# A change to a kernel

A Trainium2 kernel in raw Bass. Each change is traced through the code before it is run; then its result is given, and at the end why.

## The inputs

From the reference program:

~~~python
kernel_name = 'mk_vit_tower_d1_tok_img1024_r4_2f1231'
~~~

The reference program's inputs, by name, type and shape:

~~~text
x: float32 [16, 3, 96, 96]
L0_tok_W: float32 [256, 768]
L0_tok_b: float32 [256]
L0_tok_cls_token: float32 [1, 1, 256]
L0_tok_pos_embedding: float32 [1, 37, 256]
L0_attn_Wq: float32 [256, 1024]
L0_attn_Wk: float32 [256, 512]
L0_attn_Wv: float32 [256, 512]
L0_attn_Wo: float32 [1024, 256]
L0_ffn_shared_up: float32 [2, 128, 256]
L0_ffn_shared_down: float32 [2, 256, 128]
L0_ffn_routed_up: float32 [16, 128, 256]
L0_ffn_routed_down: float32 [16, 256, 128]
L0_ffn_router_w: float32 [16, 256]
~~~

## The kernel

This version passes the check below. Parts that the changes do not touch are left out, as marked.

~~~python
from contextlib import ExitStack
import concourse.bass as bass
from concourse import mybir
F32 = mybir.dt.float32
F32R = mybir.dt.float32r
BF16 = mybir.dt.bfloat16
ALU = mybir.AluOpType
ACT = mybir.ActivationFunctionType
AX_X = mybir.AxisListType.X
P = 128
IMAGES, PATCHES, TOKENS = 16, 36, 37
HALVES = 2
HT = IMAGES // HALVES * TOKENS
T = IMAGES * TOKENS
GROUPS = (3, 3, 2)
NG = HALVES * len(GROUPS)
GN = [g * TOKENS for g in GROUPS] * HALVES
G0 = [sum(GN[:g]) for g in range(NG)]
GMAX = max(GN)
TILES = -(-T // P)
TN = [min(P, T - i * P) for i in range(TILES)]
HID = 256
KH = HID // P
KP = 3 * 16 * 16 // P
D = 128
NH, NKV = 8, 4
ROPED = NH + NKV
QUAD = 4
NSHARED, NROUTED, TOPK = 2, 16, 4
NEXP = NSHARED + NROUTED
EXPW = KH * P + HID
SPLIT_RING = 4
WARM_UPS = 6
EARLY = 3
ACT_RING = 8
PADS = 4
MASKED = -1.0e30
EPS = 1e-5
QKV = (NH + 2 * NKV) * D
CHUNK = 512
SPANS = ((0, 2 * P), (2 * P, T))
SPAN = max(z - a for a, z in SPANS)
PIECES = ((0, 1), (2, 3), (4,))
NP = len(PIECES)
Y_BANKS = 4
SCALE = float(D) ** -0.5
def build(nc, xT, wpT, aux_w, aux_sel, w_qkv, w_o, w_ffn, w_r, cos_t, sin_t, ident_in, mask_in, out):
    outer = ExitStack()
    with outer:
        def sb(name, shape, dt=F32, scope=outer):
            return scope.enter_context(nc.sbuf_tensor(name, shape, dt))
        def sem(name):
            return outer.enter_context(nc.semaphore(name))
        aux_sb = sb("aux_sb", [P, HID])
        aux_parts = sb("aux_parts", [P, HID], F32R)
        aux_high = sb("aux_high", [P, HID], F32R)
        auxs_sb = sb("auxs_sb", [P, TOKENS])
        aux_pick = sb("aux_pick", [P, T], F32R)
        ident = sb("ident", [P, P])
        zeros = sb("zeros", [P, CHUNK], BF16)
        ident_b = sb("ident_b", [P, P], BF16)
        mask_f = sb("mask_f", [GMAX, GMAX])
        mask_b = sb("mask_b", [GMAX, QUAD, GMAX], BF16)
        cos_sb = sb("cos_sb", [P, HT])
        sin_sb = sb("sin_sb", [P, HT])
        wo_hi = sb("wo_hi", [P, NH, HID], F32R)
        wo_lo = sb("wo_lo", [P, NH, HID], F32R)
        wr_sb = sb("wr_sb", [P, KH, NROUTED])
        h = sb("h", [P, TILES, HID])
        hn = sb("hn", [P, 2, HID])
        hnT = sb("hnT", [P, KH, T])
        hnT_hi = sb("hnT_hi", [P, KH, T], F32R)
        hnT_lo = sb("hnT_lo", [P, KH, T], F32R)
        v_sb = sb("v_sb", [P, NG, NKV * D])
        stats = sb("stats", [P, 2 * TILES, 6])
        mv = sb("mv", [P, 2 * TILES, 2])
# ... lines 77 to 98 left out
        heads_lo = sb("heads_lo", [P, NH, T], F32R, late)
        att = ExitStack()
        wqkv_sb = sb("wqkv_sb", [P, KH, QKV], F32, att)
        wqkv_hi = sb("wqkv_hi", [P, KH, QKV], F32R, att)
        wqkv_lo = sb("wqkv_lo", [P, KH, QKV], F32R, att)
        qk = sb("qk", [P, ROPED, T], F32, att)
        swapped = sb("swapped", [P, 3, HT], F32, att)
        unsplit = ExitStack()
        wo_sb = sb("wo_sb", [P, NH, HID], F32, unsplit)
        unsplit.close()
        probs = sb("probs", [GMAX, 2, NH, GMAX], F32, att)
        probsT = sb("probsT", [GMAX, 2, NH, GMAX], F32, att)
        att.close()
        ffn = ExitStack()
        ffn_sb = sb("ffn_sb", [P, NEXP, EXPW], F32, ffn)
        exp_hi = sb("exp_hi", [P, SPLIT_RING, EXPW], F32R, ffn)
        exp_lo = sb("exp_lo", [P, SPLIT_RING, EXPW], F32R, ffn)
        act = sb("act", [P, ACT_RING, SPAN], F32, ffn)
        act_hi = sb("act_hi", [P, ACT_RING, SPAN], F32R, ffn)
        act_lo = sb("act_lo", [P, ACT_RING, SPAN], F32R, ffn)
        ffn.close()
        late.close()
        bank = [outer.enter_context(nc.psum_tensor(f"bank{n}", [P, CHUNK], F32)) for n in range(8)]
# ... lines 122 to 154 left out
        lo_made = sem("lo_made")
        qk_made = sem("qk_made")
        qk_swapped = sem("qk_swapped")
        qk_cos = sem("qk_cos")
        qk_sin = sem("qk_sin")
        qk_roped = sem("qk_roped")
# ... lines 161 to 197 left out
        EXPERT_LOADS = [(a, a + 3) for a in range(0, NEXP, 3)]
        OUT_STORES = [(0, 2), (2, 4), (4, TILES)]
        QKV_ORDER = (0, 2, 1, 3)
        ROPE_ORDER = [0, 8, 1, 2, 9, 3, 4, 10, 5, 6, 11, 7]
        def patches(i, k):
            if i < EARLY:
                a = (k * EARLY + i) * P
            else:
                a = KP * P * i + k * TN[i]
            return slice(a, a + TN[i])
        def load_chunk(queue, what, k):
            if what == "wp":
                queue.dma_start(wp_sb[:, k, :], wpT[:, k, :]).then_inc(l_wp[k], 16)
            else:
                early = slice(k * EARLY * P, (k + 1) * EARLY * P)
                queue.dma_start(x_sb[:, early], xT[:, early]).then_inc(l_x[k], 16)
        def token_bank(i):
            return bank[(0, 1, 6, 7, 0)[i]]
        def rope_unit(n):
            return n // ROPED, ROPE_ORDER[n % ROPED]
        def rope_bank(n):
            return 4 + n % 4 if n < ROPED else 4 + n % 2
        def rope_before(n):
            if n < ROPED:
                return n - 4 if n >= 4 else None
            return max(m for m in range(n) if rope_bank(m) == rope_bank(n))
        def tile(i):
            return slice(i * P, i * P + TN[i])
        def group(g):
            return slice(G0[g], G0[g] + GN[g])
        def half(b):
            return slice(b * HT, (b + 1) * HT)
        def tiles_with(t):
            return -(-t // P)
        def groups_with(t):
            return sum(G0[g] < t for g in range(NG))
        def quad(buf, g, c):
            return buf[0:GN[g], g % 2, QUAD * c:QUAD * c + QUAD, 0:GN[g]]
        def quad_bank(n, g, rows=None):
            return bank[n][0:rows or GN[g], 0:QUAD * GN[g]].rearrange("p (h t) -> p h t", h=QUAD)
        def per_head(buf, g, c):
            return buf[0:GN[g], g, QUAD * c:QUAD * c + QUAD].unsqueeze(2).broadcast_to([GN[g], QUAD, GN[g]])
        UNITS = [(e, b) for b in range(len(SPANS)) for e in range(SPLIT_RING)]
        UNITS += [(e, b) for e in range(SPLIT_RING, NEXP) for b in range(len(SPANS))]
        NU = len(UNITS)
        def span(b):
            return slice(*SPANS[b])
        def act_slot(e, b):
            return UNITS.index((e, b)) % ACT_RING
        def up_bank(u):
            return u % 4
        def drain(e, p):
            return NP * max(0, e - NSHARED + 1) + p
        def drained_by(u):
            e, b = UNITS[u]
            return drain(e, NP - 1 if b else 0) + 1
        ND = drain(NEXP - 1, NP - 1) + 1
        def turned_bank(n):
            return bank[(2 if n < TILES else 4) + n % TILES % 2]
        def y_bank(d):
            return bank[4 + d % Y_BANKS]
        block = outer.enter_context(nc.Block())
        @block.sync
        def _(sp):
            def load_projection(c):
                cs = slice(c * CHUNK, (c + 1) * CHUNK)
                sp.dma_start(wqkv_sb[:, :, cs], w_qkv[:, c, :, :]).then_inc(l_qkv[c], 16)
            for k in range(KP):
                load_chunk(sp, ("wp", "x")[k % 2], k)
            sp.dma_start(auxs_sb[:], aux_sel).then_inc(l_aux, 16)
            sp.dma_start(ident[:], ident_in).then_inc(l_const, 16)
            load_projection(QKV_ORDER[0])
            sp.dma_start(mask_f[:], mask_in).then_inc(l_const, 16)
            load_projection(QKV_ORDER[1])
            sp.dma_start(cos_sb[:], cos_t).then_inc(l_rope, 16)
            sp.dma_start(sin_sb[:], sin_t).then_inc(l_rope, 16)
            for c in QKV_ORDER[2:]:
                load_projection(c)
            sp.dma_start(wo_sb[:], w_o).then_inc(l_wo, 16)
            sp.dma_start(wr_sb[:], w_r).then_inc(l_wr, 16)
            sp.wait_ge(qk_made, HALVES * ROPED)
            sp.wait_ge(v_made, NG)
            for n, (a, z) in enumerate(EXPERT_LOADS):
                sp.dma_start(ffn_sb[:, a:z, :], w_ffn[:, a:z, :]).then_inc(l_ffn[n], 16)
            for n, (a, z) in enumerate(OUT_STORES):
                sp.wait_ge(y_added, ND - NP + n + 1)
                rows = TN[z - 1]
                sp.dma_start(out[a * P:(z - 1) * P + rows, :].rearrange("(i p) c -> p i c", p=rows),
                             h[0:rows, a:z, :]).then_inc(s_out, 16)
            sp.wait_ge(s_out, 16 * len(OUT_STORES))
        @block.gpsimd
        def _(pool):
            def qkv_low(n):
                c = QKV_ORDER[n]
                cs = slice(c * CHUNK, (c + 1) * CHUNK)
                pool.wait_ge(qkv_hi_made, n + 1)
                nc.gpsimd.tensor_tensor(wqkv_lo[:, :, cs], wqkv_sb[:, :, cs], wqkv_hi[:, :, cs].bitcast(F32),
                                        ALU.subtract).then_inc(qkv_lo_made, 1)
            def sine(n):
                if n == 0:
                    pool.wait_ge(l_rope, 32)
                pool.wait_ge(qk_swapped, n + 1)
                nc.gpsimd.tensor_tensor(swapped[:, n % 3, :], swapped[:, n % 3, :], sin_sb[:],
                                        ALU.mult).then_inc(qk_sin, 1)
            def normalise(g, c):
                pool.wait_ge(sc_exp, 2 * g + c + 1)
                pool.wait_ge(sc_inv, 2 * g + c + 1)
                nc.gpsimd.tensor_tensor(quad(probs, g, c), quad(probs, g, c), per_head(sinv, g, c),
                                        ALU.mult).then_inc(sc_norm, 1)
            def low_parts(e):
                pool.wait_ge(l_ffn[e // 3], 16)
                pool.wait_ge(exp_hi_made, e + 1)
                if e == 2:
                    pool.wait_ge(sc_made, 2 * NG)
                nc.gpsimd.tensor_tensor(exp_lo[:, e % SPLIT_RING, :], ffn_sb[:, e, :],
                                        exp_hi[:, e % SPLIT_RING, :].bitcast(F32),
                                        ALU.subtract).then_inc(exp_lo_made, 1)
            for n in range(0, 4):
                qkv_low(n)
            for n in range(0, 15):
                sine(n)
            normalise(0, 0)
            sine(15)
            normalise(0, 1)
            for n in range(16, 20):
                sine(n)
            normalise(1, 0)
            normalise(1, 1)
            sine(20)
            normalise(2, 0)
            for n in range(21, 24):
                sine(n)
            normalise(2, 1)
            normalise(3, 0)
            normalise(3, 1)
            for n in range(0, 3):
                low_parts(n)
            normalise(4, 0)
# ... lines 336 to 342 left out
        def _(act_e):
            for k in range(KP):
                load_chunk(act_e, ("x", "wp")[k % 2], k)
            act_e.dma_start(aux_sb[:], aux_w).then_inc(l_aux, 16)
            for i in range(EARLY, TILES):
                late_x = slice(KP * P * i, KP * (P * i + TN[i]))
                act_e.dma_start(x_sb[:, late_x], xT[:, late_x]).then_inc(l_later_x[i - EARLY], 16)
            def qkv_high(n):
                c = QKV_ORDER[n]
                cs = slice(c * CHUNK, (c + 1) * CHUNK)
                act_e.wait_ge(l_qkv[c], 16)
                nc.scalar.activation(wqkv_hi[:, :, cs], wqkv_sb[:, :, cs], ACT.Copy).then_inc(qkv_hi_made, 1)
            def keep_tokens(i):
                act_e.wait_ge(hn_made, i + 1)
                nc.scalar.activation(h[0:TN[i], i, :], token_bank(i)[0:TN[i], 0:HID], ACT.Copy).then_inc(h_kept, 1)
            def inv_std(n):
                r = slice(0, TN[n % TILES])
                act_e.wait_ge(vare_made, n + 1)
                nc.scalar.activation(lnv[r, n:n + 1], vare[r, n:n + 1], ACT.Ln, scale=-2.0).then_inc(ln_made, 1)
                act_e.wait_ge(ln_made, n + 1)
                nc.scalar.activation(y0[r, n:n + 1], lnv[r, n:n + 1], ACT.Exp, scale=-0.5).then_inc(y0_made, 1)
            def turned_high(n):
                i = n % TILES
                act_e.wait_ge(hnT_turned, n + 1)
                if n >= TILES:
                    act_e.wait_ge(qk_made, HALVES * ROPED)
                    act_e.wait_ge(v_made, NG)
                src = turned_bank(n)[:, 0:KH * TN[i]].rearrange("p (k t) -> p k t", k=KH)
                nc.scalar.activation(hnT_hi[:, :, tile(i)], src, ACT.Copy).then_inc(hi_made, 1)
            def keep_turned(n):
                i = n % TILES
                act_e.wait_ge(lo_made, n + 1)
                src = turned_bank(n)[:, 0:KH * TN[i]].rearrange("p (k t) -> p k t", k=KH)
                nc.scalar.activation(hnT[:, :, tile(i)], src, ACT.Copy).then_inc(hnT_kept, 1)
            def wo_high():
                act_e.wait_ge(l_wo, 16)
                nc.scalar.activation(wo_hi[:], wo_sb[:], ACT.Copy).then_inc(wo_hi_made, 1)
            def swap(n):
                act_e.wait_ge(qk_made, n + 1)
                if n >= 3:
                    act_e.wait_ge(qk_roped, n - 2)
                ps = bank[rope_bank(n)]
                nc.scalar.activation(swapped[0:64, n % 3, :], ps[64:128, 0:HT], ACT.Copy)
                nc.scalar.activation(swapped[64:128, n % 3, :], ps[0:64, 0:HT], ACT.Copy).then_inc(qk_swapped, 1)
            def keep_v(g):
                act_e.wait_ge(v_made, g + 1)
                nc.scalar.activation(v_sb[0:GN[g], g, :], bank[g % 2][0:GN[g], :], ACT.Copy).then_inc(v_kept, 1)
            def exps(g, c):
                act_e.wait_ge(sc_less, 2 * g + c + 1)
                nc.scalar.activation(quad(probs, g, c), quad(probs, g, c), ACT.Exp, scale=SCALE).then_inc(sc_exp, 1)
            def keep_pT(g, c):
                act_e.wait_ge(pT_turned, 2 * g + c + 1)
                if g >= 2:
                    act_e.wait_ge(pv_made, 2 * (g - 2) + c + 1)
                nc.scalar.activation(quad(probsT, g, c), quad_bank(6 + c, g), ACT.Copy).then_inc(pT_kept, 1)
            def heads_high(g, c):
                act_e.wait_ge(pv_made, 2 * g + c + 1)
                nc.scalar.activation(heads_hi[:, QUAD * c:QUAD * c + QUAD, group(g)], quad_bank(c, g, P),
                                     ACT.Copy).then_inc(pv_hi_kept, 1)
            def high_parts(e):
                act_e.wait_ge(l_ffn[e // 3], 16)
                if e >= SPLIT_RING:
                    act_e.wait_ge(y_made, drain(e - SPLIT_RING, NP - 1) + 1)
                nc.scalar.activation(exp_hi[:, e % SPLIT_RING, :], ffn_sb[:, e, :], ACT.Copy).then_inc(exp_hi_made, 1)
            def gelu(u):
                e, b = UNITS[u]
                r, n = u % ACT_RING, SPANS[b][1] - SPANS[b][0]
                act_e.wait_ge(up_made, u + 1)
                if u >= ACT_RING:
                    act_e.wait_ge(act_lo_made, u - ACT_RING + 1)
                nc.scalar.activation(act[:, r, 0:n], bank[up_bank(u)][:, 0:n], ACT.Gelu).then_inc(act_made, 1)
                if u >= ACT_RING:
                    act_e.wait_ge(y_made, drained_by(u - ACT_RING))
                nc.scalar.activation(act_hi[:, r, 0:n], bank[up_bank(u)][:, 0:n], ACT.Gelu).then_inc(act_hi_made, 1)
            def router_exp():
                act_e.wait_ge(r_less, 1)
                nc.scalar.activation(rexp[:, :, 0:NROUTED], rlog[:], ACT.Exp).then_inc(r_exp, 1)
            act_e.preload_act_table_set("natural_log_exp_and_others")
# ... lines 421 to 455 left out
            for n in range(12, 15):
                swap(n)
            exps(0, 1)
            swap(15)
            swap(16)
            keep_v(5)
            swap(17)
            swap(18)
            exps(1, 0)
            swap(19)
            keep_pT(0, 0)
            keep_pT(0, 1)
            exps(1, 1)
            exps(2, 0)
            swap(20)
            swap(21)
            exps(2, 1)
            heads_high(0, 0)
            heads_high(0, 1)
            keep_pT(1, 0)
            swap(22)
            swap(23)
            keep_pT(1, 1)
            heads_high(1, 0)
            heads_high(1, 1)
            high_parts(0)
            exps(3, 0)
            keep_pT(2, 0)
            exps(3, 1)
            exps(4, 0)
            for n in range(1, 4):
                high_parts(n)
# ... lines 488 to 554 left out
        def _(dve):
            def normed(n):
                i = n % TILES
                return token_bank(i)[0:TN[i], 0:HID] if n < TILES else h[0:TN[i], i, :]
# ... lines 559 to 586 left out
            def turned_low(n):
                i = n % TILES
                dve.wait_ge(hi_made, n + 1)
                src = turned_bank(n)[:, 0:KH * TN[i]].rearrange("p (k t) -> p k t", k=KH)
                nc.vector.tensor_tensor(hnT_lo[:, :, tile(i)], src, hnT_hi[:, :, tile(i)].bitcast(F32),
                                        ALU.subtract).then_inc(lo_made, 1)
            def cosine(n):
                b, head = rope_unit(n)
                if n == 0:
                    dve.wait_ge(l_rope, 32)
                dve.wait_ge(qk_swapped, n + 1)
                nc.vector.tensor_tensor(qk[:, head, half(b)], bank[rope_bank(n)][:, 0:HT], cos_sb[:],
                                        ALU.mult).then_inc(qk_cos, 1)
            def rope_add(n):
                b, head = rope_unit(n)
                dve.wait_ge(qk_cos, n + 1)
                dve.wait_ge(qk_sin, n + 1)
                nc.vector.tensor_tensor(qk[:, head, half(b)], qk[:, head, half(b)], swapped[:, n % 3, :],
                                        ALU.add).then_inc(qk_roped, 1)
            def rope(first, last):
                for n in range(first, last):
                    cosine(n)
                    if n > first:
                        rope_add(n - 1)
                rope_add(last - 1)
            def less_max(g, c):
                if g == 0 and c == 0:
                    dve.wait_ge(wo_lo_made, 1)
                dve.wait_ge(sc_made, 2 * g + c + 1)
                nc.vector.tensor_reduce(smax[0:GN[g], g, QUAD * c:QUAD * c + QUAD], quad_bank(2 + c, g),
                                        AX_X, ALU.max).then_inc(sc_max, 1)
                dve.wait_ge(sc_max, 2 * g + c + 1)
                if g >= 2:
                    dve.wait_ge(pT_turned, 2 * (g - 2) + c + 1)
                nc.vector.tensor_tensor(quad(probs, g, c), quad_bank(2 + c, g), per_head(smax, g, c),
                                        ALU.subtract).then_inc(sc_less, 1)
            def inv_sum(g, c):
                dve.wait_ge(sc_exp, 2 * g + c + 1)
                nc.vector.tensor_reduce(ssum[0:GN[g], g, QUAD * c:QUAD * c + QUAD], quad(probs, g, c),
                                        AX_X, ALU.add).then_inc(sc_sum, 1)
                dve.wait_ge(sc_sum, 2 * g + c + 1)
                nc.vector.reciprocal(sinv[0:GN[g], g, QUAD * c:QUAD * c + QUAD],
                                     ssum[0:GN[g], g, QUAD * c:QUAD * c + QUAD]).then_inc(sc_inv, 1)
            def heads_low(g, c):
                dve.wait_ge(pv_hi_kept, 2 * g + c + 1)
                hs = slice(QUAD * c, QUAD * c + QUAD)
                nc.vector.tensor_tensor(heads_lo[:, hs, group(g)], quad_bank(c, g, P),
                                        heads_hi[:, hs, group(g)].bitcast(F32), ALU.subtract).then_inc(pv_lo_kept, 1)
            def add_residual(i):
                dve.wait_ge(wo_made, i + 1)
                r = slice(0, TN[i])
                nc.vector.tensor_tensor(h[r, i, :], turned_bank(TILES + i)[r, 0:HID], h[r, i, :],
                                        ALU.add).then_inc(h_added, 1)
            per_expert = [P, TILES, NROUTED]
            def router_less_max():
                logits = bank[7][0:P, 0:TILES * NROUTED].rearrange("p (i r) -> p i r", i=TILES)
                dve.wait_ge(rl_made, TILES)
                nc.vector.tensor_reduce(rmax[:], logits, AX_X, ALU.max).then_inc(r_max, 1)
                nc.vector.memset(rexp[:, :, NROUTED:], -1.0).then_inc(r_pads, 1)
                dve.wait_ge(r_max, 1)
                nc.vector.tensor_tensor(rlog[:], logits, rmax[:].unsqueeze(2).broadcast_to(per_expert),
                                        ALU.subtract).then_inc(r_less, 1)
            def top_gates():
                dve.wait_ge(r_exp, 1)
                dve.wait_ge(r_pads, 1)
                for i in range(TILES):
                    nc.vector.max(rtop[:, i, :], rexp[:, i, :]).then_inc(r_top, 1)
                nc.vector.tensor_reduce(rsum[:], rexp[:, :, 0:NROUTED], AX_X, ALU.add).then_inc(r_sum, 1)
                dve.wait_ge(r_top, TILES)
# ... lines 656 to 668 left out
            def act_low(u):
                e, b = UNITS[u]
                r, n = u % ACT_RING, SPANS[b][1] - SPANS[b][0]
                dve.wait_ge(act_hi_made, u + 1)
                nc.vector.tensor_tensor(act_lo[:, r, 0:n], act[:, r, 0:n], act_hi[:, r, 0:n].bitcast(F32),
                                        ALU.subtract).then_inc(act_lo_made, 1)
# ... lines 675 to 693 left out
            def make_zeros():
                nc.vector.memset(zeros[:], 0.0).then_inc(zeros_made, 1)
            def split_added():
                dve.wait_ge(l_aux, 32)
                nc.vector.tensor_copy(aux_high[64:128, :], aux_sb[64:128, :]).then_inc(c_aux_high, 1)
                nc.vector.tensor_copy(aux_pick[:].rearrange("p (i t) -> p i t", t=TOKENS),
                                      auxs_sb[:].unsqueeze(1).broadcast_to([P, IMAGES, TOKENS])).then_inc(c_pick, 1)
                nc.vector.tensor_copy(aux_parts[0:64, :], aux_sb[0:64, :]).then_inc(c_aux, 1)
                dve.wait_ge(c_aux_high, 1)
                nc.vector.tensor_tensor(aux_parts[64:128, :], aux_sb[64:128, :], aux_high[64:128, :].bitcast(F32),
                                        ALU.subtract).then_inc(c_aux, 1)
            def constants(n):
                if n == 0:
                    dve.wait_ge(l_const, 32)
                    nc.vector.tensor_copy(ident_b[:], ident[:]).then_inc(c_made, 1)
                else:
                    nc.vector.tensor_copy(mask_b[:], mask_f[:].unsqueeze(1).broadcast_to([GMAX, QUAD, GMAX])).then_inc(c_made, 1)
            def wo_low():
                dve.wait_ge(wo_hi_made, 1)
                nc.vector.tensor_tensor(wo_lo[:], wo_sb[:], wo_hi[:].bitcast(F32), ALU.subtract).then_inc(wo_lo_made, 1)
            def zero_logits():
                dve.wait_ge(pT_kept, 2 * NG)
                nc.vector.memset(bank[7][0:P, 0:TILES * NROUTED], 0.0).then_inc(rl_zeroed, 1)
            make_zeros()
            split_added()
# ... lines 719 to 762 left out
            cosine(14)
            less_max(1, 0)
            rope_add(13)
            rope_add(14)
            inv_sum(0, 1)
            cosine(15)
            cosine(16)
            less_max(1, 1)
            rope_add(15)
            rope_add(16)
            cosine(17)
            less_max(2, 0)
            cosine(18)
            rope_add(17)
            rope_add(18)
            cosine(19)
            inv_sum(1, 0)
            rope_add(19)
            inv_sum(1, 1)
            less_max(2, 1)
            inv_sum(2, 0)
            cosine(20)
            cosine(21)
            less_max(3, 0)
            rope_add(20)
            rope_add(21)
            heads_low(0, 0)
            heads_low(0, 1)
            cosine(22)
            cosine(23)
            rope_add(22)
            rope_add(23)
            heads_low(1, 0)
            heads_low(1, 1)
            less_max(3, 1)
            less_max(4, 0)
            inv_sum(2, 1)
            inv_sum(3, 0)
            inv_sum(3, 1)
            add_residual(0)
            norm_stats(5)
            less_max(4, 1)
            heads_low(2, 0)
            less_max(5, 0)
            heads_low(2, 1)
            norm_apply(5)
# ... lines 809 to 914 left out
        def _(pe):
            def three(ps, pairs, more=False):
                for n, (a_hi, a_lo, b_hi, b_lo) in enumerate(pairs):
                    for m, (a, b) in enumerate(((a_hi, b_hi), (a_hi, b_lo), (a_lo, b_hi))):
                        last = nc.tensor.matmul(ps, a, b, start=(n == 0 and m == 0),
                                                stop=(n == len(pairs) - 1 and m == 2 and not more))
                return last
            def warm_up():
                pe.wait_ge(zeros_made, 1)
                for _ in range(WARM_UPS):
                    nc.tensor.matmul(bank[7][:], zeros[:, 0:P], zeros[:], start=True, stop=True)
            def tokens_early(k):
                pe.wait_ge(l_wp[k], 16)
                pe.wait_ge(l_x[k], 16)
                for i in range(EARLY):
                    nc.tensor.matmul(token_bank(i)[:, 0:HID], x_sb[:, patches(i, k)], wp_sb[:, k, :], start=(k == 0),
                                     stop=False)
            def tokens(i):
                pe.wait_ge(l_later_x[i - EARLY], 16)
                if i == TILES - 1:
                    pe.wait_ge(h_kept, 1)
                for k in range(KP):
                    nc.tensor.matmul(token_bank(i)[0:TN[i], 0:HID], x_sb[:, patches(i, k)], wp_sb[:, k, :],
                                     start=(k == 0), stop=False)
            def tokens_added(i):
                if i == 0:
                    pe.wait_ge(c_pick, 1)
                    pe.wait_ge(c_aux, 2)
                nc.tensor.matmul(token_bank(i)[0:TN[i], 0:HID], aux_pick[:, tile(i)], aux_parts[:], start=False,
                                 stop=True).then_inc(tok_made, 1)
            def turn_norm(n):
                i = n % TILES
                if n == 0:
                    pe.wait_ge(l_const, 32)
                pe.wait_ge(hn_made, n + 1)
                if 2 <= n < TILES:
                    pe.wait_ge(lo_made, n - 1)
                for k in range(KH):
                    last = nc.tensor.transpose(turned_bank(n)[:, k * TN[i]:(k + 1) * TN[i]],
                                               hn[0:TN[i], n % 2, k * P:(k + 1) * P], ident[0:TN[i], 0:TN[i]])
                last.then_inc(hnT_turned, 1)
            def project(n):
                b, head = rope_unit(n)
                if n % ROPED == 0:
                    pe.wait_ge(lo_made, tiles_with((b + 1) * HT))
                if n < ROPED:
                    pe.wait_ge(qkv_lo_made, QKV_ORDER.index(head * D // CHUNK) + 1)
                before = rope_before(n)
                if before is not None:
                    pe.wait_ge(qk_cos, before + 1)
                elif n >= 2:
                    pe.wait_ge(h_kept, n + 1)
                cs = slice(head * D, (head + 1) * D)
                three(bank[rope_bank(n)][:, 0:HT],
                      [(wqkv_hi[:, k, cs], wqkv_lo[:, k, cs], hnT_hi[:, k, half(b)], hnT_lo[:, k, half(b)])
                       for k in range(KH)]).then_inc(qk_made, 1)
            def values(g):
                pe.wait_ge(lo_made, tiles_with(G0[g] + GN[g]))
                if g == 0:
                    pe.wait_ge(qkv_lo_made, 4)
                if g >= 2:
                    pe.wait_ge(v_kept, g - 1)
                else:
                    pe.wait_ge(h_kept, TILES)
                vs = slice(ROPED * D, QKV)
                three(bank[g % 2][0:GN[g], :],
                      [(hnT_hi[:, k, group(g)], hnT_lo[:, k, group(g)], wqkv_hi[:, k, vs], wqkv_lo[:, k, vs])
                       for k in range(KH)]).then_inc(v_made, 1)
            def scores(g, c):
                pe.wait_ge(qk_roped, ROPED * (g // len(GROUPS)) + (c + 1) * ROPED // 2)
                if g == 0:
                    pe.wait_ge(c_made, 2)
                    pe.wait_ge(lo_made, TILES)
                if g:
                    pe.wait_ge(sc_less, 2 * (g - 1) + c + 1)
                nc.tensor.matmul(quad_bank(2 + c, g), ident_b[0:GN[g], 0:GN[g]],
                                 mask_b[0:GN[g], :, 0:GN[g]], start=True, stop=False, skip_group_check=True)
                for j in range(QUAD):
                    hd = QUAD * c + j
                    last = nc.tensor.matmul(bank[2 + c][0:GN[g], j * GN[g]:(j + 1) * GN[g]],
                                            qk[:, hd, group(g)], qk[:, NH + hd * NKV // NH, group(g)],
                                            start=False, stop=(j == QUAD - 1), skip_group_check=True)
                last.then_inc(sc_made, 1)
            def turn_probs(g, c):
                pe.wait_ge(sc_norm, 2 * g + c + 1)
                if g:
                    pe.wait_ge(pT_kept, 2 * (g - 1) + c + 1)
                else:
                    pe.wait_ge(qk_cos, ROPED)
                for j in range(QUAD):
                    last = nc.tensor.transpose(bank[6 + c][0:GN[g], j * GN[g]:(j + 1) * GN[g]],
                                               probs[0:GN[g], g % 2, QUAD * c + j, 0:GN[g]],
                                               ident[0:GN[g], 0:GN[g]])
                last.then_inc(pT_turned, 1)
            def attend(g, c):
                pe.wait_ge(pT_kept, 2 * g + c + 1)
                if g:
                    pe.wait_ge(pv_lo_kept, 2 * (g - 1) + c + 1)
                else:
                    pe.wait_ge(v_kept, NG)
                for j in range(2):
                    kv = 2 * c + j
                    last = nc.tensor.matmul(
                        bank[c][:, 2 * j * GN[g]:2 * (j + 1) * GN[g]].rearrange("p (h t) -> p h t", h=2),
                        v_sb[0:GN[g], g, kv * D:(kv + 1) * D],
                        probsT[0:GN[g], g % 2, 2 * kv:2 * kv + 2, 0:GN[g]], start=True, stop=True)
                last.then_inc(pv_made, 1)
            def project_out(i):
                pe.wait_ge(pv_lo_kept, 2 * groups_with(i * P + TN[i]))
                if i == 0:
                    pe.wait_ge(wo_lo_made, 1)
                    pe.wait_ge(qk_cos, HALVES * ROPED)
                if i >= 2:
                    pe.wait_ge(hnT_kept, i - 1)
                three(turned_bank(TILES + i)[0:TN[i], 0:HID],
                      [(heads_hi[:, k, tile(i)], heads_lo[:, k, tile(i)], wo_hi[:, k, :], wo_lo[:, k, :])
                       for k in range(NH)]).then_inc(wo_made, 1)
            def route(i):
                if i == 0:
                    pe.wait_ge(l_wr, 16)
                    pe.wait_ge(rl_zeroed, 1)
                pe.wait_ge(hnT_kept, i + 1)
                for k in range(KH):
                    last = nc.tensor.matmul(bank[7][0:TN[i], i * NROUTED:(i + 1) * NROUTED], hnT[:, k, tile(i)],
                                            wr_sb[:, k, :], start=(k == 0), stop=(k == KH - 1))
                last.then_inc(rl_made, 1)
            def up(u):
                e, b = UNITS[u]
                s, n = e % SPLIT_RING, SPANS[b][1] - SPANS[b][0]
                pe.wait_ge(exp_lo_made, e + 1)
                pe.wait_ge(lo_made, TILES + tiles_with(SPANS[b][1]))
                if u < 2:
                    pe.wait_ge(pv_lo_kept, 2 * NG)
                elif u < 4:
                    pe.wait_ge(sc_less, 2 * NG)
                else:
                    pe.wait_ge(act_hi_made, u - 3)
                three(bank[up_bank(u)][:, 0:n],
                      [(exp_hi[:, s, k * P:(k + 1) * P], exp_lo[:, s, k * P:(k + 1) * P],
                        hnT_hi[:, k, span(b)], hnT_lo[:, k, span(b)]) for k in range(KH)]).then_inc(up_made, 1)
            def down(e, p):
                d, b = drain(e, p), 1 if p else 0
# ... lines 1057 to 1061 left out
                elif d == 2:
                    pe.wait_ge(pT_kept, 2 * NG)
                else:
                    pe.wait_ge(r_less, 1)
                both = range(NSHARED) if e < NSHARED else (e,)
                for k, i in enumerate(PIECES[p]):
                    a = slice(i * P - SPANS[b][0], i * P - SPANS[b][0] + TN[i])
                    last = three(y_bank(d)[0:TN[i], k * HID:(k + 1) * HID],
                                 [(act_hi[:, act_slot(x, b), a], act_lo[:, act_slot(x, b), a],
                                   exp_hi[:, x % SPLIT_RING, KH * P:], exp_lo[:, x % SPLIT_RING, KH * P:]) for x in both])
                last.then_inc(y_made, 1)
            warm_up()
            for n in range(0, 6):
                tokens_early(n)
            for n in range(0, 3):
                tokens_added(n)
            tokens(3)
            turn_norm(0)
            tokens_added(3)
            tokens(4)
            tokens_added(4)
            turn_norm(1)
            turn_norm(2)
# ... lines 1085 to 1101 left out
            project(13)
            scores(0, 1)
            project(14)
            scores(1, 0)
            scores(1, 1)
            project(15)
            project(16)
            values(5)
            project(17)
            project(18)
            scores(2, 0)
            turn_probs(0, 0)
            project(19)
            turn_probs(0, 1)
            scores(2, 1)
            project(20)
            scores(3, 0)
            project(21)
            attend(0, 0)
            attend(0, 1)
            turn_probs(1, 0)
            project(22)
            project(23)
            turn_probs(1, 1)
            turn_probs(2, 0)
            attend(1, 0)
            attend(1, 1)
            scores(3, 1)
            scores(4, 0)
            project_out(0)
            scores(4, 1)
            attend(2, 0)
            turn_probs(2, 1)
            turn_probs(3, 0)
            scores(5, 0)
            attend(2, 1)
            turn_probs(3, 1)
# ... lines 1139 to 1235 left out
def kernel(x, L0_tok_W, L0_tok_b, L0_tok_cls_token, L0_tok_pos_embedding, L0_attn_Wq, L0_attn_Wk, L0_attn_Wv,
# ... lines 1237 to 1263 left out
    w_qkv = w_qkv.reshape(KH, P, QKV // CHUNK, CHUNK).transpose(1, 2, 0, 3)
    w_o = np.asarray(L0_attn_Wo).reshape(NH, P, HID).transpose(1, 0, 2)
    ups = np.concatenate([np.asarray(L0_ffn_shared_up), np.asarray(L0_ffn_routed_up)])
    downs = np.concatenate([np.asarray(L0_ffn_shared_down), np.asarray(L0_ffn_routed_down)])
    ups = ups.reshape(NEXP, P, KH, P).transpose(3, 0, 2, 1).reshape(P, NEXP, KH * P)
    w_ffn = np.concatenate([ups, downs.transpose(2, 0, 1)], axis=2)
    w_r = np.asarray(L0_ffn_router_w).reshape(NROUTED, KH, P).transpose(2, 1, 0)
    inv_freq = (1.0 / 10000.0 ** (np.arange(0, D, 2, dtype=np.float32) / np.float32(D))).astype(np.float32)
    freqs = np.outer(np.arange(TOKENS, dtype=np.float32), inv_freq)
    emb = np.concatenate([freqs, freqs], axis=1).T
    sign = np.where(np.arange(D) < D // 2, -1.0, 1.0)[:, None]
    cos_t = np.tile(np.cos(emb), (1, IMAGES // HALVES))
    sin_t = np.tile(np.sin(emb) * sign, (1, IMAGES // HALVES))
    image, place = np.divmod(np.arange(GMAX), TOKENS)
    allowed = (image[:, None] == image[None]) & (place[None] <= place[:, None])
    mask = np.where(allowed, 0.0, MASKED)
    arrays = {
        "xT": xT, "wpT": wpT, "aux_w": aux_w, "aux_sel": aux_sel, "w_qkv": w_qkv, "w_o": w_o, "w_ffn": w_ffn,
        "w_r": w_r, "cos_t": cos_t.astype(np.float32), "sin_t": sin_t.astype(np.float32),
        "ident_in": np.eye(P, dtype=np.float32), "mask_in": mask.astype(np.float32),
    }
    arrays = {name: np.ascontiguousarray(a) for name, a in arrays.items()}
    nc = bacc.Bacc("TRN2", target_bir_lowering=False, num_devices=1)
    args = [nc.dram_tensor(name, a.shape, mybir.dt.from_np(a.dtype), kind="ExternalInput").ap()
            for name, a in arrays.items()]
    out = nc.dram_tensor("out", (T, HID), F32, kind="ExternalOutput").ap()
# ... lines 1290 to 1293 left out
~~~

## The check

Each version is built for the chip and then run in the instruction-level simulator with its race detector on. The run must end, and the outputs must be finite and agree with the reference within bounds. A version can fail by a data race, a semaphore race, a deadlock, NaN or inf, wrong values, a read of memory that it has not written, or a refusal by the build. The simulator fills memory that was never written with NaN and refuses most reads of bytes that still belong to an earlier tile.

## Change 1, to the kernel above

~~~diff
--- before.py
+++ after.py
@@ -9,12 +9,10 @@
 AX_X = mybir.AxisListType.X
 P = 128
 IMAGES, PATCHES, TOKENS = 16, 36, 37
-HALVES = 2
-HT = IMAGES // HALVES * TOKENS
 T = IMAGES * TOKENS
-GROUPS = (3, 3, 2)
-NG = HALVES * len(GROUPS)
-GN = [g * TOKENS for g in GROUPS] * HALVES
+GROUPS = (3, 3, 3, 3, 2, 2)
+NG = len(GROUPS)
+GN = [g * TOKENS for g in GROUPS]
 G0 = [sum(GN[:g]) for g in range(NG)]
 GMAX = max(GN)
 TILES = -(-T // P)
@@ -31,7 +29,7 @@
 EXPW = KH * P + HID
 SPLIT_RING = 4
 WARM_UPS = 6
-EARLY = 3
+EARLY = 2
 ACT_RING = 8
 PADS = 4
 MASKED = -1.0e30
@@ -40,6 +38,8 @@
 CHUNK = 512
 SPANS = ((0, 2 * P), (2 * P, T))
 SPAN = max(z - a for a, z in SPANS)
+NS = len(SPANS)
+TURNS = max(a % TOKENS + z - a for a, z in SPANS)
 PIECES = ((0, 1), (2, 3), (4,))
 NP = len(PIECES)
 Y_BANKS = 4
@@ -61,8 +61,8 @@
         ident_b = sb("ident_b", [P, P], BF16)
         mask_f = sb("mask_f", [GMAX, GMAX])
         mask_b = sb("mask_b", [GMAX, QUAD, GMAX], BF16)
-        cos_sb = sb("cos_sb", [P, HT])
-        sin_sb = sb("sin_sb", [P, HT])
+        cos_sb = sb("cos_sb", [P, TURNS])
+        sin_sb = sb("sin_sb", [P, TURNS])
         wo_hi = sb("wo_hi", [P, NH, HID], F32R)
         wo_lo = sb("wo_lo", [P, NH, HID], F32R)
         wr_sb = sb("wr_sb", [P, KH, NROUTED])
@@ -102,7 +102,7 @@
         wqkv_hi = sb("wqkv_hi", [P, KH, QKV], F32R, att)
         wqkv_lo = sb("wqkv_lo", [P, KH, QKV], F32R, att)
         qk = sb("qk", [P, ROPED, T], F32, att)
-        swapped = sb("swapped", [P, 3, HT], F32, att)
+        swapped = sb("swapped", [P, 3, SPAN], F32, att)
         unsplit = ExitStack()
         wo_sb = sb("wo_sb", [P, NH, HID], F32, unsplit)
         unsplit.close()
@@ -225,8 +225,15 @@
             return slice(i * P, i * P + TN[i])
         def group(g):
             return slice(G0[g], G0[g] + GN[g])
-        def half(b):
-            return slice(b * HT, (b + 1) * HT)
+        def span(b):
+            return slice(*SPANS[b])
+        def width(b):
+            return SPANS[b][1] - SPANS[b][0]
+        def angles(b):
+            a, z = SPANS[b]
+            return slice(a % TOKENS, a % TOKENS + z - a)
+        def span_of(g):
+            return 0 if G0[g] + GN[g] <= SPANS[0][1] else 1
         def tiles_with(t):
             return -(-t // P)
         def groups_with(t):
@@ -240,8 +247,6 @@
         UNITS = [(e, b) for b in range(len(SPANS)) for e in range(SPLIT_RING)]
         UNITS += [(e, b) for e in range(SPLIT_RING, NEXP) for b in range(len(SPANS))]
         NU = len(UNITS)
-        def span(b):
-            return slice(*SPANS[b])
         def act_slot(e, b):
             return UNITS.index((e, b)) % ACT_RING
         def up_bank(u):
@@ -275,7 +280,7 @@
                 load_projection(c)
             sp.dma_start(wo_sb[:], w_o).then_inc(l_wo, 16)
             sp.dma_start(wr_sb[:], w_r).then_inc(l_wr, 16)
-            sp.wait_ge(qk_made, HALVES * ROPED)
+            sp.wait_ge(qk_made, NS * ROPED)
             sp.wait_ge(v_made, NG)
             for n, (a, z) in enumerate(EXPERT_LOADS):
                 sp.dma_start(ffn_sb[:, a:z, :], w_ffn[:, a:z, :]).then_inc(l_ffn[n], 16)
@@ -297,7 +302,8 @@
                 if n == 0:
                     pool.wait_ge(l_rope, 32)
                 pool.wait_ge(qk_swapped, n + 1)
-                nc.gpsimd.tensor_tensor(swapped[:, n % 3, :], swapped[:, n % 3, :], sin_sb[:],
+                b = rope_unit(n)[0]
+                nc.gpsimd.tensor_tensor(swapped[:, n % 3, 0:width(b)], swapped[:, n % 3, 0:width(b)], sin_sb[:, angles(b)],
                                         ALU.mult).then_inc(qk_sin, 1)
             def normalise(g, c):
                 pool.wait_ge(sc_exp, 2 * g + c + 1)
@@ -365,7 +371,7 @@
                 i = n % TILES
                 act_e.wait_ge(hnT_turned, n + 1)
                 if n >= TILES:
-                    act_e.wait_ge(qk_made, HALVES * ROPED)
+                    act_e.wait_ge(qk_made, NS * ROPED)
                     act_e.wait_ge(v_made, NG)
                 src = turned_bank(n)[:, 0:KH * TN[i]].rearrange("p (k t) -> p k t", k=KH)
                 nc.scalar.activation(hnT_hi[:, :, tile(i)], src, ACT.Copy).then_inc(hi_made, 1)
@@ -381,9 +387,9 @@
                 act_e.wait_ge(qk_made, n + 1)
                 if n >= 3:
                     act_e.wait_ge(qk_roped, n - 2)
-                ps = bank[rope_bank(n)]
-                nc.scalar.activation(swapped[0:64, n % 3, :], ps[64:128, 0:HT], ACT.Copy)
-                nc.scalar.activation(swapped[64:128, n % 3, :], ps[0:64, 0:HT], ACT.Copy).then_inc(qk_swapped, 1)
+                ps, t = bank[rope_bank(n)], width(rope_unit(n)[0])
+                nc.scalar.activation(swapped[0:64, n % 3, 0:t], ps[64:128, 0:t], ACT.Copy)
+                nc.scalar.activation(swapped[64:128, n % 3, 0:t], ps[0:64, 0:t], ACT.Copy).then_inc(qk_swapped, 1)
             def keep_v(g):
                 act_e.wait_ge(v_made, g + 1)
                 nc.scalar.activation(v_sb[0:GN[g], g, :], bank[g % 2][0:GN[g], :], ACT.Copy).then_inc(v_kept, 1)
@@ -595,13 +601,13 @@
                 if n == 0:
                     dve.wait_ge(l_rope, 32)
                 dve.wait_ge(qk_swapped, n + 1)
-                nc.vector.tensor_tensor(qk[:, head, half(b)], bank[rope_bank(n)][:, 0:HT], cos_sb[:],
+                nc.vector.tensor_tensor(qk[:, head, span(b)], bank[rope_bank(n)][:, 0:width(b)], cos_sb[:, angles(b)],
                                         ALU.mult).then_inc(qk_cos, 1)
             def rope_add(n):
                 b, head = rope_unit(n)
                 dve.wait_ge(qk_cos, n + 1)
                 dve.wait_ge(qk_sin, n + 1)
-                nc.vector.tensor_tensor(qk[:, head, half(b)], qk[:, head, half(b)], swapped[:, n % 3, :],
+                nc.vector.tensor_tensor(qk[:, head, span(b)], qk[:, head, span(b)], swapped[:, n % 3, 0:width(b)],
                                         ALU.add).then_inc(qk_roped, 1)
             def rope(first, last):
                 for n in range(first, last):
@@ -956,7 +962,7 @@
             def project(n):
                 b, head = rope_unit(n)
                 if n % ROPED == 0:
-                    pe.wait_ge(lo_made, tiles_with((b + 1) * HT))
+                    pe.wait_ge(lo_made, tiles_with(SPANS[b][1]))
                 if n < ROPED:
                     pe.wait_ge(qkv_lo_made, QKV_ORDER.index(head * D // CHUNK) + 1)
                 before = rope_before(n)
@@ -965,8 +971,8 @@
                 elif n >= 2:
                     pe.wait_ge(h_kept, n + 1)
                 cs = slice(head * D, (head + 1) * D)
-                three(bank[rope_bank(n)][:, 0:HT],
-                      [(wqkv_hi[:, k, cs], wqkv_lo[:, k, cs], hnT_hi[:, k, half(b)], hnT_lo[:, k, half(b)])
+                three(bank[rope_bank(n)][:, 0:width(b)],
+                      [(wqkv_hi[:, k, cs], wqkv_lo[:, k, cs], hnT_hi[:, k, span(b)], hnT_lo[:, k, span(b)])
                        for k in range(KH)]).then_inc(qk_made, 1)
             def values(g):
                 pe.wait_ge(lo_made, tiles_with(G0[g] + GN[g]))
@@ -981,7 +987,7 @@
                       [(hnT_hi[:, k, group(g)], hnT_lo[:, k, group(g)], wqkv_hi[:, k, vs], wqkv_lo[:, k, vs])
                        for k in range(KH)]).then_inc(v_made, 1)
             def scores(g, c):
-                pe.wait_ge(qk_roped, ROPED * (g // len(GROUPS)) + (c + 1) * ROPED // 2)
+                pe.wait_ge(qk_roped, ROPED * span_of(g) + (c + 1) * ROPED // 2)
                 if g == 0:
                     pe.wait_ge(c_made, 2)
                     pe.wait_ge(lo_made, TILES)
@@ -1023,7 +1029,7 @@
                 pe.wait_ge(pv_lo_kept, 2 * groups_with(i * P + TN[i]))
                 if i == 0:
                     pe.wait_ge(wo_lo_made, 1)
-                    pe.wait_ge(qk_cos, HALVES * ROPED)
+                    pe.wait_ge(qk_cos, NS * ROPED)
                 if i >= 2:
                     pe.wait_ge(hnT_kept, i - 1)
                 three(turned_bank(TILES + i)[0:TN[i], 0:HID],
@@ -1040,7 +1046,7 @@
                 last.then_inc(rl_made, 1)
             def up(u):
                 e, b = UNITS[u]
-                s, n = e % SPLIT_RING, SPANS[b][1] - SPANS[b][0]
+                s, n = e % SPLIT_RING, width(b)
                 pe.wait_ge(exp_lo_made, e + 1)
                 pe.wait_ge(lo_made, TILES + tiles_with(SPANS[b][1]))
                 if u < 2:
@@ -1073,8 +1079,10 @@
             warm_up()
             for n in range(0, 6):
                 tokens_early(n)
-            for n in range(0, 3):
-                tokens_added(n)
+            tokens_added(0)
+            tokens_added(1)
+            tokens(2)
+            tokens_added(2)
             tokens(3)
             turn_norm(0)
             tokens_added(3)
@@ -1272,8 +1280,8 @@
     freqs = np.outer(np.arange(TOKENS, dtype=np.float32), inv_freq)
     emb = np.concatenate([freqs, freqs], axis=1).T
     sign = np.where(np.arange(D) < D // 2, -1.0, 1.0)[:, None]
-    cos_t = np.tile(np.cos(emb), (1, IMAGES // HALVES))
-    sin_t = np.tile(np.sin(emb) * sign, (1, IMAGES // HALVES))
+    cos_t = np.tile(np.cos(emb), (1, IMAGES))[:, :TURNS]
+    sin_t = np.tile(np.sin(emb) * sign, (1, IMAGES))[:, :TURNS]
     image, place = np.divmod(np.arange(GMAX), TOKENS)
     allowed = (image[:, None] == image[None]) & (place[None] <= place[:, None])
     mask = np.where(allowed, 0.0, MASKED)
~~~

### Trace

1. The diff, hunk by hunk.
 - Constants: `HALVES` and `HT` go; `GROUPS = (3, 3, 3, 3, 2, 2)`; `EARLY` goes from 3 to 2; `NS` and `TURNS` are new.
 - `cos_sb`, `sin_sb` become `[P, TURNS]`; `swapped` becomes `[P, 3, SPAN]`.
 - Helpers: `half` is replaced by `span`, `width`, `angles`, `span_of`; `span` moves up.
 - sync, `turned_high`, `project_out`: `HALVES * ROPED` becomes `NS * ROPED`.
 - `sine`, `swap`, `cosine`, `rope_add`: the column ranges of `swapped`, `sin_sb`, `cos_sb`, `qk` and banks 4 to 7.
 - `project`: the `lo_made` wait and the columns.
 - `scores`: the `qk_roped` wait.
 - `up`: only a respelling of `n`.
 - PE order: token tile 2 becomes a late tile.
 - Host: `cos_t`, `sin_t` are cut to `TURNS`.

2. Shapes. T = 592, TILES = 5, TN = 128, 128, 128, 128, 80. SPANS are 0:256 and 256:592, widths 256 and 336, SPAN = 336. TURNS = max(256, 256 % 37 + 336) = max(256, 34 + 336) = 370. `np.tile(..., (1, 16))` gives 592 columns, cut to 370. For span 1, `angles(1)` is 34:370, and column 34 is the place of token 256 (256 - 222 = 34). The tables are right and in bounds. A projection of 336 fp32 columns is 1344 bytes, inside one 2 KiB PSUM bank.

3. Is the narrower use of `swapped` read beyond what was written? Units 0 to 11 write, multiply and add 256 columns; units 12 to 23 do the same with 336. All four instructions take the width from `rope_unit(n)[0]`, so no unwritten column is read. Slot reuse is still guarded by `act_e.wait_ge(qk_roped, n - 2)`.

4. Space and overlays. `swapped` grows by 3 * 40 * 4 = 480 bytes and each table by 296 bytes; growth is small and the total cannot be formed from the printed lines. In the `att` scope, `wo_sb` and `probs` still start together, after `swapped`, so their aliasing is unchanged in kind.

5. EARLY = 2. Early chunk k covers columns 256k to 256k + 256, so six chunks fill 0:1536. The late load of tile 2 starts at `KP * P * i` = 1536, so the layouts meet. `tokens_early` now writes banks 0 and 1; `tokens(2)` waits `l_later_x[0]` and writes bank 6 with `start=(k == 0)`. `tokens_added` still runs 0, 1, 2, 3, 4, so `tok_made` counts in the same order. The length of the list `l_later_x` and the packing of `xT` are in left-out lines and are not judged.

6. Does the smaller `lo_made` wait of `project(0)` expose unready columns? It is `tiles_with(256)` = 2, and 256 columns are exactly tiles 0 and 1. For n = 12 it is `tiles_with(592)` = 5. `project(2)` into bank 6 still waits `h_kept` 3 and `project(3)` into bank 7 waits 4. The operands are ready.

7. Groups. Old ends: 111, 222, 296, 407, 518, 592. New ends: 111, 222, 333, 444, 518, 592. In `values(g)`, `tiles_with` gives 1, 2, 3, 4, 5, 5 both times. The `values` waits therefore keep their numbers.

8. The `scores` wait moves, however. `span_of(0)` and `span_of(1)` are 0 (ends 111 and 222). `span_of(2)`: G0 = 222, end 333 > 256, so 1. The new waits on `qk_roped` are 6 and 12 for g = 0 and 1, and 12 + 6 = 18 for `scores(2, 0)`, 24 for `scores(2, 1)`. Before, group 2 had `2 // 3` = 0 and waited for 6 and 12. The data do need this: columns 256:333 of group 2 come from units 12 to 17, the heads 0, 8, 1, 2, 9, 3 of span 1. So the wait is correct in value; the question is whether the unchanged issue orders can satisfy it.

9. DVE order near that point, untouched by the diff: `cosine(15)`, `cosine(16)`, `less_max(1, 1)`, `rope_add(15)`, `rope_add(16)`, `cosine(17)`, `less_max(2, 0)`, `cosine(18)`, `rope_add(17)`. `less_max(2, 0)` starts with `dve.wait_ge(sc_made, 2 * g + c + 1)`, which is 5.
 Each `scores` call increments `sc_made` once, on `last.then_inc(sc_made, 1)`. The printed PE order is `scores(0, 1)`, `scores(1, 0)`, `scores(1, 1)`, then `scores(2, 0)`, so the fifth increment is that of `scores(2, 0)`.

10. Who brings `qk_roped` to 18? Only `rope_add` increments it, once per unit, and there are 24 units. The printed tail holds `rope_add(13)` to `rope_add(23)`, eleven calls, which leaves units 0 to 12 for the left-out lines. Before `less_max(2, 0)` the DVE has therefore issued `rope_add(0)` to `rope_add(16)`, and `qk_roped` is at most 17. Could a left-out line issue unit 17 earlier? `rope_add(17)` is printed after `cosine(18)`, the diff leaves it there, and a second one would break the count of 24 that the passing version relies on.

11. The two queues side by side. PE sits in `scores(2, 0)` at `pe.wait_ge(qk_roped, 18)`. DVE sits in `less_max(2, 0)` at `dve.wait_ge(sc_made, 5)`. `rope_add(17)` is two entries further on in the DVE stream. The Trainium skill's PSUM page states that the VectorE queue is strict FIFO, and its overview gives each engine its own instruction stream, so a later `rope_add(17)` cannot pass the wait. Each side waits for the other, with no alternative incrementer. The remaining engines do not help: ScalarE and GpSimd increment neither semaphore.

12. Is the cycle reached, or does PE stop earlier? `project(18)` uses bank 4, `rope_before(18)` = 16, and it waits `qk_cos` 17, which `cosine(16)` gives before `less_max(2, 0)`. `scores(1, 0)` and `scores(1, 1)` need 6 and 12 and pass. `values(5)` waits `v_kept` 4, from copies earlier on ScalarE. Nothing printed stops either engine before the pair in step 11.

13. Remaining places, briefly. `scores(2, 1)` needs 24, yet it is issued before `project(20)` on PE; `qk_roped` 24 needs units 20 to 23 to be projected, so PE alone would block itself there. That is a second, independent cycle, met later.

14. Weighing. The shape, table and bank changes close. The move of the rope units from halves to spans puts group 2 across the span edge while the DVE and PE orders stay those of the old halves. The stall holds on every schedule, because both waits are fixed by program order. The forecast is a deadlock at `scores(2, 0)` against `less_max(2, 0)`.

Verdict before the run: it deadlocks (chance of passing: 2 in 100).

### Result

The version deadlocked.

~~~text
DeadlockException: Deadlock detected!
simulate(): machine quiescent with 7 timeline(s) still parked — deadlock:
  Core 0: PE waits for DVE, DVE waits for PE.
  Core 0: PE is stuck at I-1766 (EventSemaphore, just before kernel.py:996): qk_roped (Sem158) is 17 and must be >= 18. DVE I-957 (TensorTensor, kernel.py:610) would add 1, but comes 5 instructions after I-949, where DVE is stuck; 6 more instructions would add to it.
  Core 0: DVE is stuck at I-949 (TensorReduce, kernel.py:622): sc_made (Sem161) is 4 and must be >= 5. PE I-1771 (Matmult, kernel.py:1000) would add 1, but comes 5 instructions after I-1766, where PE is stuck; 7 more instructions would add to it.
  Core 0: ACT is stuck at I-389 (EventSemaphore, just before kernel.py:391): qk_made (Sem154) is 19 and must be >= 20. PE I-1784 (Matmult, kernel.py:925) would add 1, but comes 16 instructions after I-1766, where PE is stuck; 4 more instructions would add to it.
  Core 0: PL is stuck at I-140 (TensorTensor, kernel.py:306): qk_swapped (Sem155) is 19 and must be >= 20. ACT I-391 (Activation, kernel.py:392) would add 1, but comes 2 instructions after I-389, where ACT is stuck; 4 more instructions would add to it.
  Core 0: SP is stuck at I-70 (EventSemaphore, just before kernel.py:286): qk_made (Sem154) is 19 and must be >= 24. PE I-1784 (Matmult, kernel.py:925) would add 1, but comes 16 instructions after I-1766, where PE is stuck; 4 more instructions would add to it.
~~~

## Trying a fix

Steps 10 and 11 found it: PE stops with `qk_roped` 17 below 18, DVE with `sc_made` 4 below 5, and `rope_add(17)` sits behind. Step 13's block on 24 comes next. The true waits must stay; group 2's calls must move on PE, DVE and ACT.

~~~diff
--- before.py
+++ after.py
@@ -476,5 +476,4 @@
             swap(20)
             swap(21)
-            exps(2, 1)
             heads_high(0, 0)
             heads_high(0, 1)
@@ -485,4 +484,5 @@
             heads_high(1, 0)
             heads_high(1, 1)
+            exps(2, 1)
             high_parts(0)
             exps(3, 0)
@@ -778,17 +778,15 @@
             rope_add(16)
             cosine(17)
-            less_max(2, 0)
             cosine(18)
             rope_add(17)
             rope_add(18)
+            less_max(2, 0)
             cosine(19)
             inv_sum(1, 0)
             rope_add(19)
             inv_sum(1, 1)
-            less_max(2, 1)
             inv_sum(2, 0)
             cosine(20)
             cosine(21)
-            less_max(3, 0)
             rope_add(20)
             rope_add(21)
@@ -799,4 +797,6 @@
             rope_add(22)
             rope_add(23)
+            less_max(2, 1)
+            less_max(3, 0)
             heads_low(1, 0)
             heads_low(1, 1)
@@ -1122,7 +1122,5 @@
             project(19)
             turn_probs(0, 1)
-            scores(2, 1)
             project(20)
-            scores(3, 0)
             project(21)
             attend(0, 0)
@@ -1135,4 +1133,6 @@
             attend(1, 0)
             attend(1, 1)
+            scores(2, 1)
+            scores(3, 0)
             scores(3, 1)
             scores(4, 0)
~~~

`rope_add(17)` now precedes `less_max(2, 0)`, and all 24 units precede `scores(2, 1)` and its readers. `scores(3, 0)` moves too, because `sc_made` and `sc_less` count calls in group order. The Pool order already puts `normalise(2, 1)` after `sine(23)`. No buffer or count changes. The printed queues close without a cycle; the remaining risk is the left-out `xT` packing for `EARLY` 2 and a later order in left-out lines. Chance of passing: 88 in 100.

The patched version passed the check.

The pass confirms that the new PE, DVE and ACT orders break both cycles, and that token values and the left-out `xT` packing hold in the simulator; the patched version was not run on a chip. The patch cures the fault and keeps the whole change. Standing behind `project(23)` is no loss for `scores(2, 1)`, which needs `qk_roped` 24, and `scores(3, 0)` has to follow it because the counts go in group order. `less_max(2, 0)` also follows `rope_add(18)`, one call more than the cycle required. No hunk was tested alone.

## Why change 1 failed

A wait that the data need can be met only if, in every in-order queue, the calls that raise its count, and the calls that these depend on, stand ahead of the wait itself and of any wait that depends on its consumer. The rule comes from the code's waits and program order. Before the change, groups 0 to 2 ended at column 296, inside the first half, so their scores needed only the first 12 rope units; the first to need all 24, `scores(3, 1)`, already stood after `project(23)`. The Trainium skill's PSUM page makes VectorE strict FIFO and matmuls in program order, so a chip would hang too (not run).

The trace in hindsight. The forecast of a deadlock was right. Steps 8 to 11 decided it. Step 5 left `l_later_x` and the packing of `xT` open, and step 12 leaned on ScalarE copies partly in left-out lines; the failing run settles that PE got past these waits to `scores(2, 0)`, and the pass of the patched version settles the token values in the simulator. The second cycle of step 13 is real in the failing order, since `scores(2, 1)` stood ahead of `project(20)`. The failing run did not reach it, and the patched version lacks it, since `scores(2, 1)` follows `project(23)` there.

To carry over. When a regrouping raises a semaphore threshold, count the increments, and the calls that feed them, that each hand-ordered queue can issue before the raised wait itself and before the first wait depending on that consumer, and do so for every engine in the loop, since a correct threshold can still close a cycle.
